# A change to a kernel

A Trainium2 kernel in raw Bass. Each change is traced through the code before it is run; then its result is given, and at the end why.

## The inputs

From the reference program:

~~~python
kernel_name = 'mk_perceiver_d2_seqx_r4_79e72f'
~~~

The reference program's inputs, by name, type and shape:

~~~text
x: float32 [1, 128, 512]
ctx_2048: float32 [1, 12544, 512]
mask_BxSx4224_bf0: bool [1, 128, 1056]
L0_xattn_W_fc: float32 [512, 512]
L0_xattn_b_fc: float32 [512]
L0_xattn_W_q: float32 [512, 512]
L0_xattn_b_q: float32 [512]
L0_xattn_W_k: float32 [512, 512]
L0_xattn_b_k: float32 [512]
L0_xattn_W_v: float32 [512, 512, 1, 1]
L0_xattn_b_v: float32 [512]
L0_attn_log_decay: float32 [16]
L0_attn_Wq: float32 [512, 512]
L0_attn_Wk: float32 [512, 512]
L0_attn_Wv: float32 [512, 512]
L0_attn_Wo: float32 [512, 512]
L0_attn_Wg1: float32 [512, 32]
L0_attn_Wg2: float32 [32, 512]
L0_attn_norm_w: float32 [512]
L0_ffn_gate_w: float32 [16, 512]
L0_ffn_w_gate: float32 [16, 512, 352]
L0_ffn_w_up: float32 [16, 512, 352]
L0_ffn_w_down: float32 [16, 352, 512]
L0_ffn_sw_gate: float32 [512, 704]
L0_ffn_sw_up: float32 [512, 704]
L0_ffn_sw_down: float32 [704, 512]
L1_xattn_wq: float32 [512, 512]
L1_xattn_wk: float32 [512, 512]
L1_xattn_wv: float32 [512, 512]
L1_xattn_wo: float32 [512, 512]
L1_attn_W_in: float32 [1024, 512]
L1_attn_W_out: float32 [512, 1024]
L1_attn_A_theta: float32 [2, 512, 16]
L1_attn_B_real: float32 [2, 512, 16]
L1_attn_B_imag: float32 [2, 512, 16]
L1_attn_C_real: float32 [2, 512, 16]
L1_attn_C_imag: float32 [2, 512, 16]
L1_attn_norm_w: float32 [512]
L1_ffn_w_up: float32 [1024, 512]
L1_ffn_w_down: float32 [512, 1024]
~~~

## The kernel

This version passes the check below. Parts that the changes do not touch are left out, as marked.

~~~python
from contextlib import ExitStack
import concourse.bass as bass
from concourse import mybir
ALU = mybir.AluOpType
ACT = mybir.ActivationFunctionType
AX = mybir.AxisListType
F32 = mybir.dt.float32
F32R = mybir.dt.float32r
BF16 = mybir.dt.bfloat16
P = 128
D = 512
KC = D // P
H = 16
DH = D // H
HG = 4
NG = H // HG
CT = 512
EPS = 1e-5
E = 16
TOPK = 4
I = 352
NE = E + 2
# ... lines 23 to 25 left out
I2 = 1024
MAGIC = 12582912.0
I32 = mybir.dt.int32
# ... lines 29 to 31 left out
def perceiver_kernel(nc, x_in, ctx_in, ctxT_in, WfcT_in, WqT_in, WkT_in, WvT_in, bcol_in, rows_in,
# ... lines 33 to 35 left out
    NTOK = ctx_in.shape[0]
    FULL = NTOK // CT
    TAIL = NTOK - FULL * CT
    NCH = FULL + 1
    assert TAIL % P == 0 and 0 < TAIL < CT and FULL % 2 == 0
    ctx = ExitStack()
    with ctx:
        def sb(name, shape, dt=F32):
            return ctx.enter_context(nc.sbuf_tensor(name, shape, dt))
        sems = {}
        def S(name):
            if name not in sems:
                sems[name] = ctx.enter_context(nc.semaphore(name))
            return sems[name]
        SC = [ctx.enter_context(nc.psum_tensor(f"scores{j}", [P, 512], F32)) for j in range(4)]
        TB = ctx.enter_context(nc.psum_tensor("turned", [P, 512], F32))
        PVB = ctx.enter_context(nc.psum_tensor("weighted", [P, 512], F32))
        GB = [ctx.enter_context(nc.psum_tensor(f"gemm{j}", [P, 512], F32)) for j in range(2)]
        BANKS = [*SC, TB, PVB, *GB]
        Wfc = [sb(f"wfc_{p}", [P, KC, D], F32R) for p in ("hi", "lo")]
        Wk = [sb(f"wk_{p}", [P, KC, D], F32R) for p in ("hi", "lo")]
        Wv = [sb(f"wv_{p}", [P, KC, D], F32R) for p in ("hi", "lo")]
        cx = [sb(f"ctx_{p}", [P, KC, CT], F32R) for p in ("hi", "lo")]
        sup = [sb(f"sup_{p}", [P, KC, CT], F32R) for p in ("hi", "lo")]
        kk = [sb(f"k_{p}", [P, NG, CT], F32R) for p in ("hi", "lo")]
# ... lines 61 to 64 left out
        def ar(at, *dims):
            n = 1
            for d in dims:
                n *= d
            assert at + n <= AR
            v = arena[:, at:at + n]
            if len(dims) == 2:
                v = v.rearrange("p (a b) -> p a b", a=dims[0])
            if len(dims) == 3:
                v = v.rearrange("p (a b c) -> p a b c", a=dims[0], b=dims[1])
            return v
# ... lines 76 to 83 left out
        ra = ar(12800, D)
        rb = ar(12288, D)
        w32 = {"k": ar(4096, KC, D), "v": ar(6144, KC, D), "fc": ar(8192, KC, D), "q": ar(10240, KC, D)}
        A_w = {"q": ar(0, KC, D), "k": ar(2048, KC, D), "v": ar(6144, KC, D), "o": ar(8704, KC, D)}
        A_g2 = arena[0:DH, 8192:8704]
        A_q, A_k, A_v, A_s = ar(10752, NG, P), ar(11264, NG, P), ar(11776, D), ar(12288, D)
        A_row = ar(12800, D)
        EW = 2 * KC * I + 3 * D
        e_gate = [ar(EW * i, KC, I) for i in range(3)]
        e_up = [ar(EW * i + KC * I, KC, I) for i in range(3)]
# ... lines 94 to 106 stand in the diff
        S_row, S_t = ar(14336, D), ar(13824, D)
# ... lines 108 to 114 stand in the diff
        xT = sb("xT", [P, KC, P])
        bcol = sb("bcol", [P, 3, KC])
        ldb = sb("log_decay", [P, H])
# ... lines 118 to 122 left out
        nb = [sb(f"nbias{i}", [P, H]) for i in range(2)]
# ... lines 124 to 129 left out
        diff = sb("distance", [P, P])
        low = sb("lower", [P, 16, 16])
        wt = sb("route", [P, NE])
        pr = sb("route_probs", [P, E])
        c1 = sb("cols", [P, H])
# ... lines 135 to 152 left out
        def ge(eng, sem, value):
            if isinstance(value, int) and value <= 0:
                return
            eng.wait_ge(sem, value)
# ... lines 157 to 169 left out
        def _(sp):
            def load(dst, src, name):
                sp.dma_start(dst, src).then_inc(S(name), 16)
            def load_w(dst, src, name):
                load(dst, src.rearrange("(c p) n -> p c n", p=P), name)
# ... lines 175 to 187 stand in the diff
            for r, part in enumerate((kk[0], kk[1], kk[0])):
# ... lines 189 to 225 left out
            sp.wait_ge(S("ctx_lo_ready"), NCH)
            load_w(A_w["q"], A_Wq, "a_wq")
            sp.wait_ge(S("sup_lo_ready"), KC * NCH)
            load_w(A_w["k"], A_Wk, "a_wk")
            sp.wait_ge(S("pv_done"), NG * FULL)
# ... lines 231 to 239 stand in the diff
                sp.dma_start(e_gate[i], one(eg_in).rearrange("(c p) n -> p c n", p=P)).then_inc(name, 16)
# ... lines 241 to 244 left out
            sp.wait_ge(S("a_projected"), 2)
# ... lines 246 to 252 stand in the diff
                    sp.wait_ge(S("down_done"), i * 3 + k + 1)
# ... lines 254 to 316 stand in the diff
                    .then_inc(S("ctx_lo_ready"), 1)
            def body(s, n_proj, n_att, n_prev, odd=None, n_next=CT):
                c = s + 1
                if n_proj:
                    for f in range(KC):
                        pool.wait_ge(S("sup_hi_ready"), KC * c + f + 1)
# ... lines 323 to 330 stand in the diff
            pool.wait_ge(S("decays_ready"), H)
            dv = decayT.rearrange("p j g c -> p (j g) c")
            pool.affine_select(out=dv, in_=dv, compare_op=ALU.is_ge, fill=0.0, base=0,
                               pattern=[[0, H], [1, P]], channel_multiplier=-1).then_inc(S("decays_masked"), 1)
# ... lines 335 to 337 left out
                body(i * 2 + 2, CT, CT, CT, 0)
# ... lines 339 to 367 stand in the diff
                        .then_inc(S("decays_ready"), 1)
            def evacuate(c, u, n):
                act.wait_ge(S("gemm_done"), NU * c + u + 1)
                bank = GB[u % 2]
                if u < 4:
                    ge(act, S("sup_lo_ready"), KC * (c - 1) + u + 1)
                    act.activation(sup32[:, u, 0:n], bank[:, 0:n], ACT.Relu,
                                   bias=bcol[:, 0, u:u + 1]).then_inc(S("unit_evacuated"), 1)
                elif u < 8:
# ... lines 377 to 381 left out
                    act.activation(kk[0][:, g, 0:n], bank[:, 0:n], ACT.Identity,
                                   bias=bcol[:, 2, g:g + 1]).then_inc(S("unit_evacuated"), 1)
                else:
                    t = u - 8
# ... lines 386 to 392 stand in the diff
                par = s % 2 if isinstance(s, int) else odd
                parity["c"] = 1 - par
                c = s + 1
                for g in range(NG):
                    first = isinstance(c, int) and c == 0
# ... lines 398 to 455 left out
            expert_turned(15, 0)
# ... lines 457 to 475 stand in the diff
        @block.tensor
        def _(pe):
# ... lines 478 to 481 left out
            pe.wait_ge(S("ident_ready"), 1)
# ... lines 483 to 500 left out
            def projection(c, u, n, order=None):
# ... lines 502 to 506 left out
                if u < 4:
# ... lines 508 to 512 left out
                    mms = [(bank[:, 0:n], Wfc[a][:, d, cols], cx[b][:, d, 0:n])
                           for d in range(KC) for a, b in ((0, 0), (0, 1), (1, 0))]
                elif u < 8:
                    cols = slice((u - 4) * P, (u - 3) * P)
# ... lines 517 to 530 stand in the diff
# ... lines 531 to 617 left out
            def product(bank, lhs, rhs, n=D):
                for c in range(KC):
                    last = pe.matmul(bank[:, 0:n], lhs[:, c, :], rhs[:, c, :], start=(c == 0), stop=(c == KC - 1))
                return last
            def product_T(bank, w, x):
                for m in range(KC):
                    for c in range(KC):
                        last = pe.matmul(bank[:, m * P:(m + 1) * P], w[:, c, m * P:(m + 1) * P], x[:, c, :],
                                         start=(c == 0), stop=(c == KC - 1))
                return last
# ... lines 628 to 631 left out
            product_T(SC[0], A_w["q"], xT[:]).then_inc(S("a_projected"), 1)
            pe.wait_ge(S("a_wk"), 16)
            product_T(SC[1], A_w["k"], xT[:]).then_inc(S("a_projected"), 1)
            pe.wait_ge(S("a_wv"), 16)
            product(SC[2], xT[:], A_w["v"]).then_inc(S("a_projected"), 1)
            pe.wait_ge(S("small_weights"), 32)
            for c in range(KC):
                last = pe.matmul(SC[3][0:DH, 0:P], A_g1[:, c, :], xT[:, c, :], start=(c == 0), stop=(c == KC - 1))
            last.then_inc(S("a_g1_done"), 1)
# ... lines 641 to 647 stand in the diff
                    rows = slice(DH * j, DH * j + DH)
                    last = pe.matmul(AB[j][:, g * P:(g + 1) * P], A_k[rows, g, :], A_q[rows, g, :],
# ... lines 650 to 656 stand in the diff
            last.then_inc(S("a_o_done"), 1)
# ... lines 658 to 664 stand in the diff
            pe.wait_ge(S("xT_ready"), 3)
            product(SC[3], xT[:], E_g[:], E).then_inc(S("logits_done"), 1)
            UB = [SC[3], PVB, GB[0]]
            def gate_up(e, k, n):
# ... lines 669 to 673 left out
                product(UB[k], xT[:], e_up[k], I).then_inc(S("gate_up_done"), 1)
# ... lines 675 to 703 left out
# ... lines 704 to 756 stand in the diff
            pe.wait_ge(S("c_wo"), 16)
            product(SC[2], xT[:], C_w["o"]).then_inc(S("c_out_done"), 1)
# ... lines 759 to 768 left out
            pe.wait_ge(S("s_wout"), 16)
# ... lines 770 to 772 left out
            def total(n):
# ... lines 774 to 798 stand in the diff
            last.then_inc(S("ffn_done"), 1)
        @block.vector
        def _(dve):
# ... lines 802 to 816 left out
            def layernorm(dst, src, name):
                link(dve.bn_stats(stat[:], src))
                link(dve.bn_aggr(mv[:], stat[:]))
# ... lines 820 to 827 stand in the diff
                    dve.wait_ge(S("dbg"), 16 * i)
            dve.memset(nb1[1][:], 1e30)
# ... lines 830 to 833 left out
# ... lines 834 to 845 stand in the diff
            dve.tensor_copy(xT[:], TB[:].rearrange("p (c n) -> p c n", c=KC)).then_inc(S("refT_ready"), 1)
            def ctx_hi(c, n):
                dve.wait_ge(S("ctx_loaded"), 16 * (c + 1))
                ge(dve, S("gemm_done"), NU * (c - 1) + 4)
# ... lines 850 to 856 stand in the diff
                dve.wait_ge(S("q_hi_ready"), NG)
                for m in range(NG):
                    dve.scalar_tensor_tensor(out=kk[1][:, m, 0:P], in0=SC[1][:, m * P:(m + 1) * P],
                                             scalar=bcol[:, 1, m:m + 1], in1=kk[0][:, m, 0:P],
                                             op0=ALU.add, op1=ALU.subtract).then_inc(S("q_lo_ready"), 1)
            def unit(c, u, n):
                if u < 4:
                    dve.wait_ge(S("unit_evacuated"), NU * c + u + 1)
                    dve.tensor_copy(sup[0][:, u, 0:n], sup32[:, u, 0:n]).then_inc(S("sup_hi_ready"), 1)
                elif u < 8:
                    g = u - 4
                    dve.wait_ge(S("unit_evacuated"), NU * c + u + 1)
                    dve.scalar_tensor_tensor(out=kk[1][:, g, 0:n], in0=GB[u % 2][:, 0:n],
                                             scalar=bcol[:, 2, g:g + 1], in1=kk[0][:, g, 0:n],
                                             op0=ALU.add, op1=ALU.subtract).then_inc(S("k_lo_ready"), 1)
# ... lines 872 to 937 left out
            def norm_and_turn(i, bank):
                layernorm(xn[:], xa[:], "xn_ready")
                dve.wait_ge(S("xn_turned"), i + 1)
                dve.tensor_copy(xT[:], bank[:].rearrange("p (c n) -> p c n", c=KC)).then_inc(S("xT_ready"), 1)
            def flat(v):
                return v.rearrange("p a b -> p (a b)")
            norm_and_turn(1, TB)
            def silu(dst, bank, n):
                dve.wait_ge(S("a_tanh"), n)
# ... lines 947 to 954 stand in the diff
                dj = flat(decayT[:, j, :, :])
# ... lines 956 to 961 left out
            link(dve.reduce_sum(c1[:], A_s.rearrange("p (h i) -> p h i", h=H), AX.X))
            link(dve.tensor_scalar(c1[:], c1[:], 1.0 / DH, EPS, ALU.mult, ALU.add))
# ... lines 964 to 976 stand in the diff
            link(dve.reduce_max(c1[:, 0:1], SC[3][:, 0:E], AX.X))
            dve.tensor_scalar(c1[:, 0:1], c1[:, 0:1], -1.0, None, ALU.mult).then_inc(S("route_nmax_ready"), 1)
# ... lines 979 to 997 left out
            def hidden(e, k):
                dve.wait_ge(S("mid_tanh"), e + 1)
                dve.tensor_scalar(mid[k], mid[k], 0.5, 0.5, ALU.mult, ALU.add).then_inc(S("mid_sigmoid"), 1)
# ... lines 1001 to 1009 left out
            dve.wait_ge(S("down_done"), NE)
# ... lines 1011 to 1024 stand in the diff
                dve.wait_ge(S("c_max_done"), c + 1)
                dve.scalar_tensor_tensor(out=nb1[odd][:], in0=q1[:], scalar=-SCALE1, in1=nb1[1 - odd][:],
                                         op0=ALU.mult, op1=ALU.min).then_inc(S("c_nbias_low"), 1)
# ... lines 1028 to 1036 stand in the diff
                dve.wait_ge(S("c_pv_done"), c + 1)
# ... lines 1038 to 1064 stand in the diff
            dve.wait_ge(S("s_xi_done"), 1)
# ... lines 1066 to 1070 left out
            link(dve.tensor_tensor(xa[:], xa[:], xn[:], ALU.add))
# ... lines 1072 to 1078 stand in the diff
            snapshot(5)
# ... lines 1080 to 1094 left out
            def quantize(n, name):
                y = had[1][:, 0:n]
                link(dve.tensor_reduce(q1[:], y, AX.X, ALU.max, apply_absolute_value=True))
                link(dve.tensor_scalar(q1[:], q1[:], 1e-5, None, ALU.max))
                link(dve.reciprocal(c1[:, 0:1], q1[:]))
                link(dve.tensor_scalar(c1[:, 0:1], c1[:, 0:1], 127.0, None, ALU.mult))
                link(dve.tensor_scalar(y, y, c1[:, 0:1], MAGIC, ALU.mult, ALU.add))
                link(dve.tensor_scalar(y, y, -MAGIC, 127.0, ALU.add, ALU.min))
                dve.tensor_scalar(y, y, -127.0, None, ALU.max).then_inc(S(name), 1)
            def ternary(w, parts, i, name):
                w2 = flat(w)
                link(dve.reciprocal(wri[:, i:i + 1], wsc[:, i:i + 1]))
                link(dve.tensor_scalar(w2, w2, wri[:, i:i + 1], MAGIC, ALU.mult, ALU.add))
                link(dve.tensor_scalar(w2, w2, -MAGIC, 1.0, ALU.add, ALU.min))
                for p, (dst, src) in enumerate(parts):
                    last = dve.tensor_scalar(dst, src, -1.0, None, ALU.max)
                last.then_inc(S(name), 1)
            def mean_abs(w, i, name):
# ... lines 1113 to 1116 left out
                link(dve.tensor_scalar(wsc[:, i:i + 1], SC[3][:, i:i + 1], 1.0 / (D * I2), 1e-5, ALU.mult, ALU.max))
# ... lines 1118 to 1129 stand in the diff
            for half in range(2):
                last = dve.tensor_scalar(had[1][:, half * D:(half + 1) * D], GB[half][:], c2[:, 0:1], 0.0,
                                         ALU.mult, ALU.max)
# ... lines 1133 to 1150 stand in the diff
    g = lambda name: np.ascontiguousarray(np.asarray(a[name]))
# ... lines 1152 to 1154 left out
    Wv = np.asarray(a["L0_xattn_W_v"]).reshape(D, D)
# ... lines 1156 to 1177 left out
def kernel(**inputs):
# ... lines 1179 to 1183 left out
    for name, a in _layout(inputs):
        arrays[f"in_{name}"] = a
        args.append(nc.dram_tensor(f"in_{name}", a.shape, _mybir.dt.from_np(a.dtype), kind="ExternalInput").ap())
# ... lines 1187 to 1190 left out
~~~

## The check

Each version is built for the chip and then run in the instruction-level simulator with its race detector on. The run must end, and the outputs must be finite and agree with the reference within bounds. A version can fail by a data race, a semaphore race, a deadlock, NaN or inf, wrong values, a read of memory that it has not written, or a refusal by the build. The simulator fills memory that was never written with NaN and refuses most reads of bytes that still belong to an earlier tile. The race detector takes semaphore waits and drains, with what follows from them, as order. Queue order serves between TensorE's matmuls and transposes, except in the row-tile case below; on another engine it does not order a compute instruction's write after an earlier compute instruction's read, whatever the distance. It also counts as data races, when nothing orders them, two engines on one PSUM bank and 32-partition quadrant, reads included; two matmuls from different row tiles of one tiling mode into one bank and quadrant; and two Pool instructions in which different Q7 cores both read or both write the same 16 partitions, the cores being counted from each operand's start partition. A wait on an engine's compute instruction covers its earlier compute instructions. Most reads of SBUF or PSUM bytes last written under another tensor's name are refused, padding included.

## Change 1, to the kernel above

~~~diff
--- before.py
+++ after.py
@@ -94,13 +94,14 @@
         e_down = [ar(EW * i + 2 * KC * I, 3, D) for i in range(3)]
         mid = [ar(3 * EW + I * i, I) for i in range(3)]
         midT = [ar(3 * EW + 3 * I + 3 * P * i, 3, P) for i in range(3)]
-        C_w = {"q": ar(0, KC, D), "k": ar(2048, KC, D), "v": ar(4352, KC, D), "o": ar(6400, KC, D)}
-        C_ctx = [ar(0, KC, D), ar(2048, KC, D)]
-        C_ctxT = [ar(8704, KC, CT), ar(10752, KC, CT)]
-        C_v, C_k = ar(4352, D), ar(4864, KC, P)
+        C_w = {"q": ar(0, KC, D), "k": ar(8704, KC, D), "v": ar(10752, KC, D), "o": ar(8704, KC, D)}
+        C_ctx = [ar(6400, KC, D), ar(0, KC, D)]
+        C_ctxT = [ar(2048, KC, CT), ar(4352, KC, CT)]
         C_p = [ar(12800, CT), ar(13312, CT)]
-        C_pT = [ar(13824, CT), ar(14336, CT)]
-        C_q = ar(14848, KC, P)
+        C_v, C_q, C_k = ar(13824, D), ar(14336, KC, P), ar(14848, KC, P)
+        C_Tparts, C_parts = [cx, Wfc], [sup, Wk]
+        C_pparts = [[kk[x][:, i, :] for x in range(2)] for i in range(2)]
+        C_qparts = [Wv[x][:, :, 0:P] for x in range(2)]
         S_b, S_c = ar(5376, 2, NC8, DS), ar(5632, 2, NC8, DS)
         S_in, S_out = ar(8704, KC, I2), ar(0, NC8, D)
         S_y = ar(12800, NC8, P)
@@ -108,7 +109,6 @@
         U32, D32 = ar(4096, KC, I2), ar(8704, NC8, D)
         had = [ar(12800, I2), ar(13824, I2)]
         ident = sb("ident", [P, P])
-        identb = sb("identb", [P, P], BF16)
         ones = sb("ones", [P, P])
         xa = sb("xa", [P, D])
         xn = sb("xn", [P, D])
@@ -175,13 +175,13 @@
             load(xa[:], x_in, "x_loaded")
             load_w(w32["fc"], WfcT_in, "wfc_loaded")
             load_w(ctx32, ctxT_in[:, 0:CT], "ctx_loaded")
-            load(ra, rows_in[0, :].partition_broadcast(P), "bfc_row_loaded")
-            load(bcol[:], bcol_in, "bcol_loaded")
+            load(ra, rows_in[0, :].partition_broadcast(P), "biases_loaded")
+            load(bcol[:], bcol_in, "biases_loaded")
             load_w(w32["q"], WqT_in, "wq_loaded")
             load_w(w32["k"], WkT_in, "wk_loaded")
             load_w(w32["v"], WvT_in, "wv_loaded")
-            load(rb, rows_in[1, :].partition_broadcast(P), "bv_row_loaded")
-            load(ldb[:], ld_in.partition_broadcast(P), "ld_loaded")
+            load(rb, rows_in[1, :].partition_broadcast(P), "bv_decay_loaded")
+            load(ldb[:], ld_in.partition_broadcast(P), "bv_decay_loaded")
             sp.wait_ge(S("q_hi_ready"), NG)
             sp.wait_ge(S("q_lo_ready"), NG)
             qs = qstack[:].rearrange("p (g j) n -> p g j n", j=HG)
@@ -231,9 +231,9 @@
             load_w(A_w["v"], A_Wv, "a_wv")
             sp.wait_ge(S("weighted_read"), NCH)
             load(A_g2, A_Wg2, "a_g2")
-            load_w(A_w["o"], A_Wo, "a_wo")
+            load_w(A_w["o"], A_Wo, "a_out_weights")
             sp.wait_ge(S("rescaled"), NCH)
-            load(A_row, rows_in[2, :].partition_broadcast(P), "a_row")
+            load(A_row, rows_in[2, :].partition_broadcast(P), "a_out_weights")
             def load_expert(e, i):
                 one = (lambda w: w[e]) if isinstance(e, int) else (lambda w: w[bass.ds(e, 1)].squeeze(0))
                 name = S(f"expert_loaded{i}")
@@ -246,7 +246,7 @@
             load_expert(0, 0)
             sp.wait_ge(S("a_gate_done"), 1)
             load_expert(1, 1)
-            sp.wait_ge(S("x2_ready"), 1)
+            sp.wait_ge(S("x_ready"), 1)
             load_expert(2, 2)
             with sp.Fori(0, NE // 3 - 1) as i:
                 for k in range(3):
@@ -254,63 +254,67 @@
                     load_expert(i * 3 + (k + 3), k)
             sp.wait_ge(S("down_done"), NE - 2)
             load_w(C_w["q"], C_wqT, "c_wq")
+            load_w(C_ctxT[0], ctxT_in[:, 0:CT], "c_ctxT_loaded0")
+            sp.wait_ge(S("down_done"), NE - 1)
+            load_w(C_ctxT[1], ctxT_in[:, CT:2 * CT], "c_ctxT_loaded1")
+            load_w(C_ctx[0], ctx_in[0:CT, :], "c_ctx_loaded0")
+            sp.wait_ge(S("down_done"), NE)
             load_w(C_w["k"], C_wkT, "c_wk")
-            sp.wait_ge(S("down_done"), NE - 1)
             load_w(C_w["v"], C_wvT, "c_wv")
-            load_w(C_w["o"], C_woT, "c_wo")
-            sp.wait_ge(S("down_done"), NE)
+            sp.wait_ge(S("c_projected"), 1)
+            load_w(C_ctx[1], ctx_in[CT:2 * CT, :], "c_ctx_loaded1")
             def load_ctx(c, n, odd):
                 at = c * CT
                 sl = slice(at, at + n) if isinstance(at, int) else bass.ds(at, n)
-                ge(sp, S("c_scores_done"), c - 1)
+                sp.wait_ge(S("c_ctxT_lo"), c - 1)
                 sp.dma_start(C_ctxT[odd][:, :, 0:n], ctxT_in[:, sl].rearrange("(c p) n -> p c n", p=P))\
                     .then_inc(S(f"c_ctxT_loaded{odd}"), 16)
-                ge(sp, S("c_pv_done"), c - 1)
-                if isinstance(c, int) and c == 0:
-                    sp.wait_ge(S("c_qkv_done"), 1)
+                sp.wait_ge(S("c_ctx_lo"), c - 1)
                 sp.dma_start(C_ctx[odd][:, 0:n // P, :], ctx_in[sl, :].rearrange("(t p) d -> p t d", p=P))\
                     .then_inc(S(f"c_ctx_loaded{odd}"), 16)
-            load_ctx(0, CT, 0)
-            load_ctx(1, CT, 1)
-            load(S_b, S_B, "s_bc")
-            load(S_c, S_C, "s_bc")
-            with sp.Fori(0, (FULL - 2) // 2) as i:
-                load_ctx(i * 2 + 2, CT, 0)
-                load_ctx(i * 2 + 3, CT, 1)
+            load_ctx(2, CT, 0)
+            load_ctx(3, CT, 1)
+            sp.wait_ge(S("c_projected"), 2)
+            load_w(C_w["o"], C_woT, "c_wo")
+            with sp.Fori(0, (FULL - 4) // 2) as i:
+                load_ctx(i * 2 + 4, CT, 0)
+                load_ctx(i * 2 + 5, CT, 1)
             load_ctx(FULL, TAIL, 0)
+            sp.wait_ge(S("c_ctxT_lo"), NCH)
+            sp.wait_ge(S("c_ctx_lo"), NCH)
             sp.wait_ge(S("c_scores_done"), NCH)
+            load_w(S_out, S_WoutT, "s_wout")
+            load(S_b, S_B, "s_small")
+            load(S_c, S_C, "s_small")
+            sp.wait_ge(S("c_out_done"), 1)
             load_w(S_in, S_WinT, "s_win")
-            sp.wait_ge(S("c_pv_done"), NCH)
-            load_w(S_out, S_WoutT, "s_wout")
-            load(S_row, rows_in[3, :].partition_broadcast(P), "s_row")
-            sp.wait_ge(S("x4_ready"), 1)
+            load(S_row, rows_in[3, :].partition_broadcast(P), "s_small")
+            sp.wait_ge(S("x_ready"), 2)
             sp.wait_ge(S("coef_ready"), 1)
             load_w(U32, up_in, "up_loaded")
             sp.wait_ge(S("s_xi_done"), 1)
             load_w(D32, down_in, "down_loaded")
-            sp.wait_ge(S("x6_ready"), 1)
+            sp.wait_ge(S("x_ready"), 3)
             sp.dma_start(out, xa[:]).then_inc(S("stored"), 16)
             sp.wait_ge(S("stored"), 16)
         @block.gpsimd
         def _(pool):
-            pool.memset(ident[:], 0.0).then_inc(S("ident_zero"), 1)
-            pool.wait_ge(S("ident_zero"), 1)
+            pool.memset(ident[:], 0.0).then_inc(S("pool_linked"), 1)
+            pool.wait_ge(S("pool_linked"), 1)
             pool.affine_select(out=ident[:], in_=ident[:], compare_op=ALU.not_equal, fill=1.0, base=0,
                                pattern=[[-1, P]], channel_multiplier=1).then_inc(S("ident_ready"), 1)
-            pool.iota(diff[:].bitcast(I32), pattern=[[1, P]], base=0, channel_multiplier=-1).then_inc(S("iota_ready"), 1)
-            pool.wait_ge(S("iota_ready"), 1)
-            pool.tensor_copy(diff[:], diff[:].bitcast(I32)).then_inc(S("distance_float"), 1)
-            pool.wait_ge(S("distance_float"), 1)
+            pool.iota(diff[:].bitcast(I32), pattern=[[1, P]], base=0, channel_multiplier=-1).then_inc(S("pool_linked"), 1)
+            pool.wait_ge(S("pool_linked"), 2)
+            pool.tensor_copy(diff[:], diff[:].bitcast(I32)).then_inc(S("pool_linked"), 1)
+            pool.wait_ge(S("pool_linked"), 3)
             pool.tensor_scalar(diff[:], diff[:], 0.0, None, ALU.max).then_inc(S("distance_ready"), 1)
-            pool.memset(ones[:], 1.0).then_inc(S("ones_ready"), 1)
-            pool.memset(low[:], 1.0).then_inc(S("low_ones"), 1)
-            pool.wait_ge(S("low_ones"), 1)
+            pool.memset(ones[:], 1.0)
+            pool.memset(low[:], 1.0).then_inc(S("pool_linked"), 1)
+            pool.wait_ge(S("pool_linked"), 4)
             pool.affine_select(out=low[:], in_=low[:], compare_op=ALU.is_gt, fill=0.0, base=0,
                                pattern=[[1, 16], [-1, 16]], channel_multiplier=0).then_inc(S("low_ready"), 1)
-            pool.wait_ge(S("ident_ready"), 1)
-            pool.tensor_copy(identb[:], ident[:]).then_inc(S("identb_ready"), 1)
-            pool.wait_ge(S("wk_hi_ready"), 1)
-            pool.tensor_tensor(Wk[1][:], w32["k"], Wk[0][:], ALU.subtract).then_inc(S("wk_lo_ready"), 1)
+            pool.wait_ge(S("w_hi_ready"), 2)
+            pool.tensor_tensor(Wk[1][:], w32["k"], Wk[0][:], ALU.subtract).then_inc(S("w_lo_ready"), 1)
             def ctx_lo(c, n):
                 pool.wait_ge(S("ctx_hi_ready"), c + 1)
                 pool.tensor_tensor(cx[1][:, :, 0:n], ctx32[:, :, 0:n], cx[0][:, :, 0:n], ALU.subtract)\
@@ -323,8 +327,8 @@
                         pool.tensor_tensor(sup[1][:, f, 0:n_proj], sup32[:, f, 0:n_proj], sup[0][:, f, 0:n_proj],
                                            ALU.subtract).then_inc(S("sup_lo_ready"), 1)
                     if isinstance(c, int) and c == 0:
-                        pool.wait_ge(S("wv_hi_ready"), 1)
-                        pool.tensor_tensor(Wv[1][:], w32["v"], Wv[0][:], ALU.subtract).then_inc(S("wv_lo_ready"), 1)
+                        pool.wait_ge(S("w_hi_ready"), 3)
+                        pool.tensor_tensor(Wv[1][:], w32["v"], Wv[0][:], ALU.subtract).then_inc(S("w_lo_ready"), 1)
                     if n_next:
                         ctx_lo(c + 1, n_next)
             body(-1, CT, 0, 0)
@@ -339,29 +343,42 @@
             body(FULL - 3, CT, CT, CT)
             body(FULL - 2, CT, CT, CT, n_next=TAIL)
             body(FULL - 1, TAIL, CT, CT, n_next=0)
-            if dbg is not None:
-                for n in range(len(dbg)):
-                    pool.wait_ge(S(f"snap{n + 1}"), 1)
-                    pool.dma_start(dbg[n], xa[:]).then_inc(S("dbg"), 16)
+            def pool_snap(n):
+                if dbg is not None and len(dbg) >= n:
+                    pool.wait_ge(S(f"snap{n}"), 1)
+                    pool.dma_start(dbg[n - 1], xa[:]).then_inc(S("dbg"), 16)
+            pool_snap(1)
+            pool_snap(2)
+            pool_snap(3)
+            def c_ctxT_lo(c, n, odd):
+                pool.wait_ge(S("c_ctxT_hi"), c + 1)
+                pool.tensor_tensor(C_Tparts[odd][1][:, :, 0:n], C_ctxT[odd][:, :, 0:n], C_Tparts[odd][0][:, :, 0:n],
+                                   ALU.subtract).then_inc(S("c_ctxT_lo"), 1)
+            with pool.Fori(0, FULL // 2) as i:
+                c_ctxT_lo(i * 2, CT, 0)
+                c_ctxT_lo(i * 2 + 1, CT, 1)
+            c_ctxT_lo(FULL, TAIL, 0)
+            pool_snap(4)
+            pool_snap(5)
         @block.scalar
         def _(act):
             act.wait_ge(S("wfc_loaded"), 16)
-            act.activation(Wfc[0][:], w32["fc"], ACT.Copy).then_inc(S("wfc_hi_ready"), 1)
+            act.activation(Wfc[0][:], w32["fc"], ACT.Copy).then_inc(S("w_hi_ready"), 1)
             act.wait_ge(S("ctx_loaded"), 16)
             act.activation(cx[0][:], ctx32, ACT.Copy).then_inc(S("ctx_hi_ready"), 1)
             act.wait_ge(S("wk_loaded"), 16)
-            act.activation(Wk[0][:], w32["k"], ACT.Copy).then_inc(S("wk_hi_ready"), 1)
-            act.wait_ge(S("bcol_loaded"), 16)
+            act.activation(Wk[0][:], w32["k"], ACT.Copy).then_inc(S("w_hi_ready"), 1)
+            act.wait_ge(S("biases_loaded"), 32)
             def wv_hi():
                 act.wait_ge(S("wv_loaded"), 16)
-                act.activation(Wv[0][:], w32["v"], ACT.Copy).then_inc(S("wv_hi_ready"), 1)
+                act.activation(Wv[0][:], w32["v"], ACT.Copy).then_inc(S("w_hi_ready"), 1)
             def q_hi():
                 act.wait_ge(S("q_done"), 1)
                 for m in range(NG):
                     act.activation(kk[0][:, m, 0:P], SC[1][:, m * P:(m + 1) * P], ACT.Identity,
                                    bias=bcol[:, 1, m:m + 1]).then_inc(S("q_hi_ready"), 1)
             def decays():
-                act.wait_ge(S("ld_loaded"), 16)
+                act.wait_ge(S("bv_decay_loaded"), 32)
                 act.wait_ge(S("distance_ready"), 1)
                 for h in range(H):
                     act.activation(decayT[:, h % HG, h // HG, :], diff[:], ACT.Exp, scale=ldb[:, h:h + 1])\
@@ -386,7 +403,7 @@
                     if not unit_live(u, n):
                         return
                     if isinstance(c, int) and c <= 1:
-                        act.wait_ge(S("wk_lo_ready" if c == 0 else "wv_lo_ready"), 1)
+                        act.wait_ge(S("w_lo_ready"), c + 1)
                     ge(act, S("pv_done"), NG * (c - 1))
                     act.activation(vv_of(c)[:, t, :], bank[:, :], ACT.Copy).then_inc(S("unit_evacuated"), 1)
             def body(s, n_proj, n_att, n_prev, odd=None):
@@ -457,19 +474,47 @@
             expert_tanh(17, 2)
             expert_turned(16, 1)
             expert_turned(17, 2)
-            def attend(c, n, odd, first=False):
+            def c_ctxT_hi(c, n, odd, fills):
+                act.wait_ge(S(f"c_ctxT_loaded{odd}"), fills * 16)
+                ge(act, S("c_scores_done"), c - 1)
+                act.activation(C_Tparts[odd][0][:, :, 0:n], C_ctxT[odd][:, :, 0:n], ACT.Copy)\
+                    .then_inc(S("c_ctxT_hi"), 1)
+            def c_ctx_hi(c, n, odd, fills):
+                act.wait_ge(S(f"c_ctx_loaded{odd}"), fills * 16)
+                ge(act, S("c_pv_done"), c - 1)
+                act.activation(C_parts[odd][0][:, 0:n // P, :], C_ctx[odd][:, 0:n // P, :], ACT.Copy)\
+                    .then_inc(S("c_ctx_hi"), 1)
+            def attend(c, n, odd):
                 act.wait_ge(S("c_nbias_ready"), c + 1)
                 ge(act, S("c_turn_done"), c - 1)
                 act.activation(C_p[odd][:, 0:n], SC[odd][:, 0:n], ACT.Exp, bias=nb1[odd][:], scale=SCALE1,
                                accum_out=lc1[odd][:]).then_inc(S("c_exp_done"), 1)
                 act.activation(f1[odd][:], df1[:], ACT.Exp).then_inc(S("c_factor_ready"), 1)
+            act.wait_ge(S("down_done"), NE)
+            c_ctxT_hi(0, CT, 0, 1)
+            act.wait_ge(S("c_projected"), 1)
+            act.activation(C_qparts[0], SC[2][:].rearrange("p (c n) -> p c n", c=KC), ACT.Copy)\
+                .then_inc(S("c_q_hi"), 1)
+            c_ctxT_hi(1, CT, 1, 1)
+            c_ctx_hi(0, CT, 0, 1)
             attend(0, CT, 0)
+            c_ctxT_hi(2, CT, 0, 2)
+            c_ctx_hi(1, CT, 1, 1)
             attend(1, CT, 1)
+            c_ctxT_hi(3, CT, 1, 2)
+            c_ctx_hi(2, CT, 0, 2)
             attend(2, CT, 0)
             with act.Fori(0, FULL // 2 - 2) as i:
+                c_ctxT_hi(i * 2 + 4, CT, 0, i + 3)
+                c_ctx_hi(i * 2 + 3, CT, 1, i + 2)
                 attend(i * 2 + 3, CT, 1)
+                c_ctxT_hi(i * 2 + 5, CT, 1, i + 3)
+                c_ctx_hi(i * 2 + 4, CT, 0, i + 3)
                 attend(i * 2 + 4, CT, 0)
+            c_ctxT_hi(FULL, TAIL, 0, FULL // 2 + 1)
+            c_ctx_hi(FULL - 1, CT, 1, FULL // 2)
             attend(FULL - 1, CT, 1)
+            c_ctx_hi(FULL, TAIL, 0, FULL // 2 + 1)
             attend(FULL, TAIL + P, 0)
             act.wait_ge(S("s_out_done"), 1)
             act.activation(S_t, SC[2][:], ACT.Square, accum_out=c1[:, 0:1]).then_inc(S("s_squares"), 1)
@@ -517,14 +562,14 @@
                     if u == 4:
                         pe.wait_ge(S("sup_hi_ready"), KC * (c + 1) - 1)
                         if isinstance(c, int) and c == 0:
-                            pe.wait_ge(S("wk_lo_ready"), 1)
+                            pe.wait_ge(S("w_lo_ready"), 1)
                     mms = [(bank[:, 0:n], Wk[a][:, d, cols], sup[b][:, d, 0:n])
                            for ds in (range(KC - 1), (KC - 1,)) for a, b in ((0, 0), (1, 0)) for d in ds]
                     mms += [(bank[:, 0:n], Wk[0][:, d, cols], sup[1][:, d, 0:n]) for d in range(KC)]
                 else:
                     cols = slice((u - 8) * P, (u - 7) * P)
                     if u == 8 and isinstance(c, int) and c == 0:
-                        pe.wait_ge(S("wv_lo_ready"), 1)
+                        pe.wait_ge(S("w_lo_ready"), 2)
                     mms = [(bank[:, :], sup[a][:, d, cols], Wv[b][:, d, :])
                            for d in range(KC) for a, b in ((0, 0), (0, 1), (1, 0))]
                 which = range(12) if order is None else range(6 * order, 6 * order + 6)
@@ -641,7 +686,7 @@
             pe.wait_ge(S("a_g1T_ready"), 1)
             pe.wait_ge(S("a_g2"), 16)
             pe.matmul(TB[:], A_g1T[:], A_g2, start=True, stop=True).then_inc(S("a_gate_done"), 1)
-            pe.wait_ge(S("a_k_ready"), 1)
+            pe.wait_ge(S("a_silu_done"), 1)
             AB = [GB[0], GB[1], PVB, SC[3]]
             for g in range(NG):
                 for j in range(HG):
@@ -650,7 +695,7 @@
                                      start=True, stop=True)
             last.then_inc(S("a_scores_done"), 1)
             pe.wait_ge(S("a_decayed"), HG)
-            pe.wait_ge(S("a_v_ready"), 1)
+            pe.wait_ge(S("a_silu_done"), 2)
             for h in range(H):
                 last = pe.matmul(SC[1][:, h * DH:(h + 1) * DH], decayT[:, h % HG, h // HG, :],
                                  A_v[:, h * DH:(h + 1) * DH], start=True, stop=True)
@@ -658,7 +703,7 @@
             pe.wait_ge(S("a_normed"), 1)
             turn4(SC[2], xn[:], "a_turned")
             pe.wait_ge(S("a_oT_ready"), 1)
-            pe.wait_ge(S("a_wo"), 16)
+            pe.wait_ge(S("a_out_weights"), 32)
             product(TB, xT[:], A_w["o"]).then_inc(S("a_out_done"), 1)
             pe.wait_ge(S("xn_ready"), 3)
             turn4(SC[0], xn[:], "xn_turned")
@@ -704,53 +749,62 @@
             turn4(TB, xn[:], "xn_turned")
             pe.wait_ge(S("xT_ready"), 4)
             pe.wait_ge(S("c_wq"), 16)
-            product_T(SC[0], C_w["q"], xT[:]).then_inc(S("c_q_done"), 1)
-            pe.wait_ge(S("c_wk"), 16)
-            product_T(SC[1], C_w["k"], xT[:]).then_inc(S("c_k_done"), 1)
-            pe.wait_ge(S("c_wv"), 16)
-            product(SC[2], xT[:], C_w["v"]).then_inc(S("c_qkv_done"), 1)
-            pe.wait_ge(S("c_qkv_ready"), 3)
-            def c_scores(c, n, odd, fills):
-                pe.wait_ge(S(f"c_ctxT_loaded{odd}"), fills * 16)
+            product_T(SC[2], C_w["q"], xT[:]).then_inc(S("c_projected"), 1)
+            TT = [TB, GB[0]]
+            VB = [PVB, GB[1]]
+            THREE = ((0, 0), (1, 0), (0, 1))
+            def c_scores(c, n, odd):
+                pe.wait_ge(S("c_ctxT_lo"), c + 1)
                 ge(pe, S("c_exp_done"), c - 1)
-                for d in range(KC):
-                    last = pe.matmul(SC[odd][:, 0:n], C_q[:, d, :], C_ctxT[odd][:, d, 0:n],
-                                     start=(d == 0), stop=(d == KC - 1))
                 if n < CT:
+                    pe.wait_ge(S("c_qkv_ready"), 3)
                     for d in range(KC):
-                        last = pe.matmul(SC[odd][:, n:n + P], C_q[:, d, :], C_k[:, d, :],
-                                         start=(d == 0), stop=(d == KC - 1))
+                        pe.matmul(SC[odd][:, n:n + P], C_q[:, d, :], C_k[:, d, :],
+                                  start=(d == 0), stop=(d == KC - 1))
+                for i, (a, b) in enumerate(THREE):
+                    for d in range(KC):
+                        last = pe.matmul(SC[odd][:, 0:n], C_qparts[a][:, d, :], C_Tparts[odd][b][:, d, 0:n],
+                                         start=(i == 0 and d == 0), stop=(i == 2 and d == KC - 1))
                 last.then_inc(S("c_scores_done"), 1)
-            def c_values(c, n, odd, fills):
+            def c_turn(c, n, odd):
                 nt = n // P + (1 if n < CT else 0)
                 pe.wait_ge(S("c_exp_done"), c + 1)
                 ge(pe, S("c_pT_ready"), c - 1)
                 for t in range(nt):
                     last = pe.transpose(TT[odd][:, t * P:(t + 1) * P], C_p[odd][:, t * P:(t + 1) * P], ident[:])
                 last.then_inc(S("c_turn_done"), 1)
+            def c_values(c, n, odd):
                 pe.wait_ge(S("c_pT_ready"), c + 1)
-                pe.wait_ge(S(f"c_ctx_loaded{odd}"), fills * 16)
+                pe.wait_ge(S("c_ctx_lo"), c + 1)
                 ge(pe, S("c_summed"), c - 1)
-                for t in range(nt):
-                    v = C_ctx[odd][:, t, :] if t < n // P else C_v
-                    last = pe.matmul(VB[odd][:], C_pT[odd][:, t * P:(t + 1) * P], v, start=(t == 0), stop=(t == nt - 1))
+                mms = [(C_pparts[odd][a][:, t * P:(t + 1) * P], C_parts[odd][b][:, t, :])
+                       for a, b in THREE for t in range(n // P)]
+                if n < CT:
+                    mms.append((diff[:], C_v))
+                for i, (l, r) in enumerate(mms):
+                    last = pe.matmul(VB[odd][:], l, r, start=(i == 0), stop=(i == len(mms) - 1))
                 last.then_inc(S("c_pv_done"), 1)
-            TT = [TB, GB[0]]
-            VB = [PVB, GB[1]]
-            def c_pair(c, fills):
-                c_scores(c + 1, CT, 1, fills)
-                c_values(c, CT, 0, fills)
-                c_scores(c + 2, CT, 0, fills + 1)
-                c_values(c + 1, CT, 1, fills)
-            c_scores(0, CT, 0, 1)
-            c_pair(0, 1)
+            def c_chunk(c, odd):
+                c_turn(c, CT, odd)
+                c_scores(c + 1, CT, 1 - odd)
+                c_values(c, CT, odd)
+            pe.wait_ge(S("c_q_parts"), 1)
+            c_scores(0, CT, 0)
+            pe.wait_ge(S("c_wk"), 16)
+            product_T(SC[3], C_w["k"], xT[:]).then_inc(S("c_projected"), 1)
+            pe.wait_ge(S("c_wv"), 16)
+            pe.wait_ge(S("c_qkv_ready"), 1)
+            product(SC[2], xT[:], C_w["v"]).then_inc(S("c_projected"), 1)
+            for c in range(3):
+                c_chunk(c, c % 2)
             with pe.Fori(0, FULL // 2 - 2) as i:
-                c_pair(i * 2 + 2, i + 2)
-            c_scores(FULL - 1, CT, 1, FULL // 2)
-            c_values(FULL - 2, CT, 0, FULL // 2)
-            c_scores(FULL, TAIL, 0, FULL // 2 + 1)
-            c_values(FULL - 1, CT, 1, FULL // 2)
-            c_values(FULL, TAIL, 0, FULL // 2 + 1)
+                c_chunk(i * 2 + 3, 1)
+                c_chunk(i * 2 + 4, 0)
+            c_turn(FULL - 1, CT, 1)
+            c_scores(FULL, TAIL, 0)
+            c_values(FULL - 1, CT, 1)
+            c_turn(FULL, TAIL, 0)
+            c_values(FULL, TAIL, 0)
             pe.wait_ge(S("c_normed"), 1)
             turn4(SC[1], xn[:], "c_o_turned")
             pe.wait_ge(S("c_oT_ready"), 1)
@@ -774,25 +828,25 @@
                 pe.wait_ge(S("abs_sums"), n + 1)
                 pe.matmul(SC[3][:, n:n + 1], ones[:], wab[:, n:n + 1], start=True, stop=True)\
                     .then_inc(S("abs_total"), 1)
-            pe.wait_ge(S("up_quantized"), 1)
+            pe.wait_ge(S("quantized"), 1)
             for c in range(KC):
                 last = pe.transpose(SC[0][:, c * P:(c + 1) * P], had[1][:, c * P:(c + 1) * P], ident[:])
-            last.then_inc(S("up_turned"), 1)
+            last.then_inc(S("quantized_turned"), 1)
             total(0)
-            pe.wait_ge(S("up_qT_ready"), 1)
-            pe.wait_ge(S("up_ternary"), 1)
+            pe.wait_ge(S("qT_ready"), 1)
+            pe.wait_ge(S("ternary_ready"), 1)
             for half in range(2):
                 for c in range(KC):
                     last = pe.matmul(GB[half][:], cx[0][:, c, 0:P], Wfc[half][:, c, :],
                                      start=(c == 0), stop=(c == KC - 1))
             last.then_inc(S("up_done"), 1)
-            pe.wait_ge(S("down_quantized"), 1)
+            pe.wait_ge(S("quantized"), 2)
             for m in range(NC8):
                 last = pe.transpose(SC[m // 4][:, (m % 4) * P:(m % 4 + 1) * P], had[1][:, m * P:(m + 1) * P], ident[:])
-            last.then_inc(S("down_turned"), 1)
+            last.then_inc(S("quantized_turned"), 1)
             total(1)
-            pe.wait_ge(S("down_qT_ready"), 1)
-            pe.wait_ge(S("down_ternary"), 1)
+            pe.wait_ge(S("qT_ready"), 2)
+            pe.wait_ge(S("ternary_ready"), 2)
             for m in range(NC8):
                 last = pe.matmul(TB[:], sup[m // 4][:, m % 4, 0:P], Wk[m // 4][:, m % 4, :],
                                  start=(m == 0), stop=(m == NC8 - 1))
@@ -820,8 +874,7 @@
                 link(dve.tensor_scalar(mv[:, 1:2], mv[:, 1:2], EPS, None, ALU.add))
                 inverse_sqrt(rstd[:], mv[:, 1:2])
                 dve.tensor_scalar(dst, src, mv[:, 0:1], rstd[:, 0:1], ALU.subtract, ALU.mult).then_inc(S(name), 1)
-            for b, v in ((nb[1], 1e30),):
-                dve.memset(b[:], v).then_inc(S("nbias_start"), 1)
+            dve.memset(nb[1][:], 1e30)
             def snapshot(i):
                 if dbg is not None and len(dbg) >= i:
                     dve.memset(q1[:], 0.0).then_inc(S(f"snap{i}"), 1)
@@ -834,12 +887,12 @@
             layernorm(xn[:], xa[:], "xn_ready")
             dve.wait_ge(S("xn_turned"), 1)
             dve.tensor_copy(xT[:], TB[:].rearrange("p (c n) -> p c n", c=KC)).then_inc(S("xT_ready"), 1)
-            dve.wait_ge(S("wfc_hi_ready"), 1)
+            dve.wait_ge(S("w_hi_ready"), 1)
             dve.tensor_tensor(Wfc[1][:], w32["fc"], Wfc[0][:], ALU.subtract).then_inc(S("wfc_lo_ready"), 1)
             dve.wait_ge(S("ctx_hi_ready"), 1)
             dve.tensor_tensor(cx[1][:], ctx32, cx[0][:], ALU.subtract).then_inc(S("ctx_lo_ready"), 1)
             dve.wait_ge(S("ref_done"), 1)
-            dve.wait_ge(S("bfc_row_loaded"), 16)
+            dve.wait_ge(S("biases_loaded"), 32)
             link(dve.tensor_tensor(xn[:], SC[0][:], ra, ALU.add))
             dve.tensor_scalar(xn[:], xn[:], 0.0, None, ALU.max).then_inc(S("ref_ready"), 1)
             dve.wait_ge(S("ref_turned"), 1)
@@ -850,7 +903,7 @@
                 dve.tensor_copy(cx[0][:, :, 0:n], ctx32[:, :, 0:n]).then_inc(S("ctx_hi_ready"), 1)
             dve.wait_ge(S("ref_ready"), 1)
             link(dve.tensor_tensor(xa[:], xa[:], xn[:], ALU.add))
-            dve.wait_ge(S("bv_row_loaded"), 16)
+            dve.wait_ge(S("bv_decay_loaded"), 32)
             link(dve.tensor_tensor(xa[:], xa[:], rb, ALU.add))
             dve.memset(oT, 0.0)
             def q_lo():
@@ -947,8 +1000,8 @@
                 link(dve.tensor_scalar(dst, dst, 0.5, 0.5, ALU.mult, ALU.add))
                 return dve.tensor_tensor(dst, dst, bank[:], ALU.mult)
             link(silu(flat(A_q), SC[0], 1))
-            silu(flat(A_k), SC[1], 2).then_inc(S("a_k_ready"), 1)
-            silu(A_v, SC[2], 3).then_inc(S("a_v_ready"), 1)
+            silu(flat(A_k), SC[1], 2).then_inc(S("a_silu_done"), 1)
+            silu(A_v, SC[2], 3).then_inc(S("a_silu_done"), 1)
             dve.wait_ge(S("a_scores_done"), 1)
             dve.wait_ge(S("decays_masked"), 1)
             for j, bank in enumerate((GB[0], GB[1], PVB, SC[3])):
@@ -964,13 +1017,13 @@
             inverse_sqrt(c2[:], c1[:])
             x3 = xn[:].rearrange("p (h i) -> p h i", h=H)
             link(dve.tensor_tensor(x3, x3, c2[:].unsqueeze(2).broadcast_to([P, H, DH]), ALU.mult))
-            dve.wait_ge(S("a_row"), 16)
+            dve.wait_ge(S("a_out_weights"), 32)
             dve.tensor_tensor(xn[:], xn[:], A_row, ALU.mult).then_inc(S("a_normed"), 1)
             dve.wait_ge(S("a_turned"), 1)
             dve.tensor_copy(xT[:], SC[2][:].rearrange("p (c n) -> p c n", c=KC)).then_inc(S("a_oT_ready"), 1)
             dve.wait_ge(S("a_out_done"), 1)
             link(dve.tensor_tensor(xa[:], xa[:], TB[:], ALU.add))
-            dve.memset(c1[:, 0:1], 0.0).then_inc(S("x2_ready"), 1)
+            dve.memset(c1[:, 0:1], 0.0).then_inc(S("x_ready"), 1)
             snapshot(2)
             norm_and_turn(2, SC[0])
             dve.wait_ge(S("logits_done"), 1)
@@ -1011,14 +1064,17 @@
             link(dve.tensor_tensor(xa[:], xa[:], GB[1][:], ALU.add))
             snapshot(3)
             norm_and_turn(3, TB)
-            dve.wait_ge(S("c_q_done"), 1)
-            dve.tensor_copy(flat(C_q), SC[0][:]).then_inc(S("c_qkv_ready"), 1)
-            dve.wait_ge(S("c_qkv_done"), 1)
-            dve.tensor_copy(flat(C_k), SC[1][:]).then_inc(S("c_qkv_ready"), 1)
-            dve.tensor_copy(C_v, SC[2][:]).then_inc(S("c_qkv_ready"), 1)
+            dve.wait_ge(S("c_q_hi"), 1)
+            dve.tensor_tensor(C_qparts[1], SC[2][:].rearrange("p (c n) -> p c n", c=KC), C_qparts[0],
+                              ALU.subtract).then_inc(S("c_q_parts"), 1)
+            dve.tensor_copy(flat(C_q), SC[2][:]).then_inc(S("c_qkv_ready"), 1)
             link(dve.memset(xn[:], 0.0))
             TT = [TB, GB[0]]
             VB = [PVB, GB[1]]
+            def c_ctx_lo(c, n, odd):
+                dve.wait_ge(S("c_ctx_hi"), c + 1)
+                dve.tensor_tensor(C_parts[odd][1][:, 0:n // P, :], C_ctx[odd][:, 0:n // P, :],
+                                  C_parts[odd][0][:, 0:n // P, :], ALU.subtract).then_inc(S("c_ctx_lo"), 1)
             def running_max(c, n, odd):
                 dve.wait_ge(S("c_scores_done"), c + 1)
                 dve.reduce_max(q1[:], SC[odd][:, 0:n], AX.X).then_inc(S("c_max_done"), 1)
@@ -1028,9 +1084,16 @@
                 dve.wait_ge(S("c_nbias_low"), c + 1)
                 ge(dve, S("c_factor_ready"), c)
                 dve.tensor_tensor(df1[:], nb1[odd][:], nb1[1 - odd][:], ALU.subtract).then_inc(S("c_nbias_ready"), 1)
-            def summed(c, n, odd):
+            def turned(c, n, odd):
                 dve.wait_ge(S("c_turn_done"), c + 1)
-                dve.tensor_copy(C_pT[odd][:, 0:n], TT[odd][:, 0:n]).then_inc(S("c_pT_ready"), 1)
+                hi, lo = C_pparts[odd]
+                dve.tensor_copy(hi[:, 0:n], TT[odd][:, 0:n]).then_inc(S("c_pT_hi"), 1)
+                dve.wait_ge(S("c_pT_hi"), c + 1)
+                last = dve.tensor_tensor(lo[:, 0:n], TT[odd][:, 0:n], hi[:, 0:n], ALU.subtract)
+                if n < CT:
+                    last = dve.tensor_copy(diff[:], TT[odd][:, n:n + P])
+                last.then_inc(S("c_pT_ready"), 1)
+            def summed(c, odd):
                 dve.wait_ge(S("c_factor_ready"), c + 1)
                 dve.scalar_tensor_tensor(out=ls1[:], in0=ls1[:], scalar=f1[odd][:], in1=lc1[odd][:],
                                          op0=ALU.mult, op1=ALU.add)
@@ -1038,27 +1101,37 @@
                 dve.scalar_tensor_tensor(out=xn[:], in0=xn[:], scalar=f1[odd][:], in1=VB[odd][:],
                                          op0=ALU.mult, op1=ALU.add).then_inc(S("c_summed"), 1)
                 dve.wait_ge(S("c_summed"), c + 1)
+            def c_chunk(c, odd):
+                turned(c, CT, odd)
+                running_max(c + 1, CT, 1 - odd)
+                c_ctx_lo(c + 1, CT, 1 - odd)
+                summed(c, odd)
             running_max(0, CT, 0)
-            with dve.Fori(0, (FULL - 2) // 2) as i:
-                running_max(i * 2 + 1, CT, 1)
-                summed(i * 2, CT, 0)
-                running_max(i * 2 + 2, CT, 0)
-                summed(i * 2 + 1, CT, 1)
-            running_max(FULL - 1, CT, 1)
-            summed(FULL - 2, CT, 0)
+            c_ctx_lo(0, CT, 0)
+            dve.wait_ge(S("c_projected"), 2)
+            dve.tensor_copy(flat(C_k), SC[3][:]).then_inc(S("c_qkv_ready"), 1)
+            dve.wait_ge(S("c_projected"), 3)
+            dve.tensor_copy(C_v, SC[2][:]).then_inc(S("c_qkv_ready"), 1)
+            c_chunk(0, 0)
+            with dve.Fori(0, FULL // 2 - 1) as i:
+                c_chunk(i * 2 + 1, 1)
+                c_chunk(i * 2 + 2, 0)
+            turned(FULL - 1, CT, 1)
             running_max(FULL, TAIL + P, 0)
-            summed(FULL - 1, CT, 1)
-            summed(FULL, TAIL + P, 0)
+            c_ctx_lo(FULL, TAIL, 0)
+            summed(FULL - 1, 1)
+            turned(FULL, TAIL, 0)
+            summed(FULL, 0)
             link(dve.reciprocal(ls1[:], ls1[:]))
             dve.tensor_scalar(xn[:], xn[:], ls1[:], None, ALU.mult).then_inc(S("c_normed"), 1)
             dve.wait_ge(S("c_o_turned"), 1)
             dve.tensor_copy(xT[:], SC[1][:].rearrange("p (c n) -> p c n", c=KC)).then_inc(S("c_oT_ready"), 1)
             dve.wait_ge(S("c_out_done"), 1)
             link(dve.tensor_tensor(xa[:], xa[:], SC[2][:], ALU.add))
-            dve.memset(c1[:, 0:1], 0.0).then_inc(S("x4_ready"), 1)
+            dve.memset(c1[:, 0:1], 0.0).then_inc(S("x_ready"), 1)
             snapshot(4)
             norm_and_turn(4, TB)
-            dve.wait_ge(S("s_bc"), 32)
+            dve.wait_ge(S("s_small"), 48)
             link(dve.tensor_tensor(S_b, S_b, S_c, ALU.mult))
             link(dve.tensor_tensor(S_b[:, 0, :, :], S_b[:, 0, :, :], S_b[:, 1, :, :], ALU.subtract))
             dve.reduce_sum(coef[:], S_b[:, 0, :, :], AX.X).then_inc(S("coef_ready"), 1)
@@ -1072,7 +1145,7 @@
             dve.wait_ge(S("s_squares"), 1)
             link(dve.tensor_scalar(c1[:, 0:1], c1[:, 0:1], 1.0 / D, F32_EPS, ALU.mult, ALU.add))
             inverse_sqrt(c2[:, 0:1], c1[:, 0:1])
-            dve.wait_ge(S("s_row"), 16)
+            dve.wait_ge(S("s_small"), 48)
             link(dve.scalar_tensor_tensor(out=xn[:], in0=SC[2][:], scalar=c2[:, 0:1], in1=S_row,
                                           op0=ALU.mult, op1=ALU.mult))
             link(dve.tensor_tensor(xa[:], xa[:], xn[:], ALU.add))
@@ -1118,12 +1191,12 @@
             layernorm(xn[:], xa[:], "xn_ready")
             dve.wait_ge(S("xn_ready"), 6)
             hadamard(xn[:], D)
-            quantize(D, "up_quantized")
-            dve.wait_ge(S("up_turned"), 1)
+            quantize(D, "quantized")
+            dve.wait_ge(S("quantized_turned"), 1)
             dve.tensor_copy(cx[0][:, :, 0:P], SC[0][:].rearrange("p (c n) -> p c n", c=KC))\
-                .then_inc(S("up_qT_ready"), 1)
+                .then_inc(S("qT_ready"), 1)
             mean_abs(U32, 0, "up_loaded")
-            ternary(U32, [(Wfc[i][:], U32[:, :, i * D:(i + 1) * D]) for i in range(2)], 0, "up_ternary")
+            ternary(U32, [(Wfc[i][:], U32[:, :, i * D:(i + 1) * D]) for i in range(2)], 0, "ternary_ready")
             link(dve.tensor_tensor(c2[:, 0:1], q1[:], wsc[:, 0:1], ALU.mult))
             link(dve.tensor_scalar(c2[:, 0:1], c2[:, 0:1], 1.0 / 127.0, None, ALU.mult))
             dve.wait_ge(S("up_done"), 1)
@@ -1133,18 +1206,18 @@
             link(last)
             link(dve.tensor_tensor(U32[:, 0, :], had[1], had[1], ALU.mult))
             hadamard(U32[:, 0, :], I2)
-            quantize(I2, "down_quantized")
-            dve.wait_ge(S("down_turned"), 1)
+            quantize(I2, "quantized")
+            dve.wait_ge(S("quantized_turned"), 2)
             for half in range(2):
                 last = dve.tensor_copy(sup[half][:, :, 0:P], SC[half][:].rearrange("p (c n) -> p c n", c=KC))
-            last.then_inc(S("down_qT_ready"), 1)
+            last.then_inc(S("qT_ready"), 1)
             mean_abs(D32, 1, "down_loaded")
-            ternary(D32, [(Wk[i][:], D32[:, KC * i:KC * i + KC, :]) for i in range(2)], 1, "down_ternary")
+            ternary(D32, [(Wk[i][:], D32[:, KC * i:KC * i + KC, :]) for i in range(2)], 1, "ternary_ready")
             link(dve.tensor_tensor(c2[:, 0:1], q1[:], wsc[:, 1:2], ALU.mult))
             link(dve.tensor_scalar(c2[:, 0:1], c2[:, 0:1], 1.0 / 127.0, None, ALU.mult))
             dve.wait_ge(S("ffn_done"), 1)
             dve.scalar_tensor_tensor(out=xa[:], in0=TB[:], scalar=c2[:, 0:1], in1=xa[:],
-                                     op0=ALU.mult, op1=ALU.add).then_inc(S("x6_ready"), 1)
+                                     op0=ALU.mult, op1=ALU.add).then_inc(S("x_ready"), 1)
 def _layout(a):
     import numpy as np
     t = lambda name: np.ascontiguousarray(np.asarray(a[name]).T)
~~~

### Trace

1. Hunks in order.
 - Arena map: C_w, C_ctx, C_ctxT, C_v, C_q and C_k move. The new operand pairs alias cx, Wfc, sup, Wk, kk and Wv.
 - `identb` is removed.
 - SP: `biases_loaded`, `bv_decay_loaded`, `a_out_weights`, `s_small` and `x_ready` merge older semaphores. The loads of the cross-attention phase are reordered.
 - Pool: `pool_linked` replaces four names and `w_lo_ready` replaces two. A `c_ctxT_lo` loop is added.
 - ACT: `w_hi_ready`; `c_ctxT_hi` and `c_ctx_hi` are placed around `attend`.
 - PE: q goes to SC[2], k to SC[3], v to SC[2]; three-product scores and values; `c_turn` is split out.
 - DVE: q parts, `c_ctx_lo`, `turned` with `c_pT_hi`, a new chunk order; FFN semaphores merged.

2. Arena against the experts. EW = 2·4·352 + 1536 = 4352, so the slots start at 0, 4352 and 8704, and the last ends at 13056. Experts 15, 16 and 17 use slots 0, 1 and 2. `down_done` ≥ 16 precedes q (0–2048) and C_ctxT[0] (2048–4096). ≥ 17 precedes C_ctxT[1] (4352–6400) and C_ctx[0] (6400–8448). ≥ 18 precedes k (8704–10752) and v (10752–12800). C_ctx[1] (0–2048) waits `c_projected` ≥ 1, after q is read. C_k ends at 15360, exactly where the old C_q ended. No load lands early.

3. Can "o" at 8704 overwrite k too soon? `sp.wait_ge(S("c_projected"), 2)` follows k's product, since PE increments for q, then k, then v. S_in at 8704–12800 waits `c_out_done`. S_out (0–4096), S_b and S_c (from 5376) wait both lo counts at NCH. S_row at 14336 overlies C_q and comes after `c_out_done`. These close.

4. Merged DMA semaphores: could a wait pass on a mixture of completions? The waits are 32, 32, 32 and 48, the full totals of two, two, two and three DMAs. The Trainium skill's DMA page says only the full count means all data landed, and these are the full counts. Does S_row, loaded after `c_out_done`, hold DVE in a cycle? DVE's first `s_small` wait stands after its own wait on `c_out_done`, and SP needs nothing later from DVE before that load. No cycle.

5. Merged compute semaphores. `w_hi_ready` rises on ACT as fc, k, v. DVE waits 1, Pool waits 2 and 3. `w_lo_ready` rises on Pool as k, v; PE waits 1 and 2, ACT waits c+1 = 1 and 2. `x_ready` rises only on DVE. `quantized`, `quantized_turned`, `qT_ready` and `ternary_ready` each have one incrementing engine and are read as 1 then 2. `pool_linked` reaches 1 to 4, with each wait before the next linked write. The memset of `ones` has no increment, but Pool's later `w_lo_ready` increments cover it before `total`.

6. Removed names: `identb` and `nbias_start` have no printed use left; lines left out cannot be checked here. The memset of nb[1] precedes later linked DVE work.

7. Are the aliased operands free? ACT runs `act.wait_ge(S("down_done"), NE)` before writing cx[0]. PE had read cx, sup, Wfc, Wk, Wv and the k data long before. The Pool and DVE reads of the hi parts were consumed by PE through `ctx_lo_ready`, `sup_lo_ready` and `k_lo_ready`. Pool's lo writes follow `c_ctxT_hi`, DVE's follow `c_ctx_hi`. Every read names the tensor just written, at widths n or n//P.

8. First trips.
 - SC[2] gets q; ACT writes hi (`c_q_hi`), DVE writes lo (`c_q_parts`) and copies C_q (`c_qkv_ready` 1).
 - PE scores(0) needs `c_ctxT_lo` ≥ 1, which needs only ACT's hi(0).
 - k goes into SC[3]. v into SC[2] waits `c_qkv_ready` ≥ 1, so both readers of the bank are done.
 - DVE does running_max(0), ctx_lo(0), then the C_k and C_v copies.
 - ACT does T_hi(1), ctx_hi(0), attend(0). All advance.

9. Deadlock in trips 0 to 3? ACT T_hi(2) needs the second fill of C_ctxT[0]. SP's load_ctx(2) needs `c_ctxT_lo` ≥ 1: met. ACT ctx_hi(1) needs the first fill only. attend(1) needs running_max(1), hence scores(1), hence lo(1) with T_hi(1) already issued. SP load_ctx(3) needs `c_ctxT_lo` ≥ 2, and `c_ctx_lo` ≥ 2 for its second part, which DVE produces in chunk 0 after running_max(1). ctx_hi(2) needs `c_pv_done` ≥ 1: PE values(0) follows scores(1) and needs pT(0) and ctx_lo(0). attend(2) needs scores(2), with T_hi(2) already done. No ring.

10. Middle trip, ACT i = 0: T_hi(4) with fills 3 (chunks 0, 2, 4); its load needs `c_ctxT_lo` ≥ 3 and SP past `c_ctx_lo` ≥ 2. It also needs scores_done ≥ 3, made in PE chunk 1. ctx_hi(3) has fills 2 (chunks 1, 3) and pv_done ≥ 2. Then attend(3) needs scores(3), whose T_hi(3) is earlier. T_hi(5) has fills 3; SP reaches its load past `c_ctx_lo` ≥ 3, from DVE chunk 1. Progress holds.

11. Ends. The ACT loop covers attend 3…FULL−2. PE chunks 0–2 plus FULL−4 more reach FULL−2. The DVE loop covers 1…FULL−2. SP covers 4…FULL−1, then FULL. Pool covers 0…FULL−1, then FULL. Fills for FULL−1 and FULL are FULL/2 and FULL/2+1, as written.

12. Overwrites in the ring.
 - T_hi(c) waits scores_done ≥ c−1, so scores(c−2) is read.
 - ctx_hi(c) waits pv_done ≥ c−1.
 - C_p waits turn_done ≥ c−1; TT waits pT_ready ≥ c−1; VB waits summed ≥ c−1; SC[odd] waits exp_done ≥ c−1.
 - The kk write in `turned(c)` waits turn(c), which follows values(c−1) on PE.
 - nb1[odd] was read by the previous df1 on the same DVE. `dve.wait_ge(S("c_pT_hi"), c + 1)` stands between, before each later running_max, and covers that read.
 - df1 waits `c_factor_ready`. The lo subtraction reads hi after its own wait.

13. Is the tail arithmetic right? scores(FULL) first runs a complete fp32 group into columns n:n+P, then opens columns 0:n with start. The Trainium skill says first_mm clears bits, not data, so the finished columns survive. The pT tail goes to `diff`, whose ACT readers ended before `decays_masked`, which DVE awaited. The values append `(diff[:], C_v)`, both F32; the rest are F32R pairs. hi·hi, lo·hi and hi·lo keep nearly fp32 accuracy.

14. Legality: Pool touches SBUF only, DVE reads at most one PSUM tensor per instruction, and outputs of 512 columns fit a bank. Banks GB and PVB hold expert results that DVE read before `xT_ready` ≥ 4.

15. The riskiest new access is ACT's refill of cx and Wfc beside Pool and PE; `ge(act, S("c_scores_done"), c - 1)` closes it, as PE had waited Pool's lo. No fault was found; left-out uses of removed names remain the residual risk. The forecast is a pass.

Verdict before the run: it passes the check (chance of passing: 83 in 100).

### Result

The version passed the check.

## Why change 1 passed

A near version failed with a data race:

~~~text
PsumBankConflict: PSUM bank conflict (core 0): PE WRITE(scores2) and the earlier DVE READ(scores2) both use PSUM bank 2, partitions 0-31, and nothing orders them: the earlier instruction is DVE instruction #1770 and engine PE is only synchronized with DVE instructions through #1769.
Prior Instruction I-5698 : DVE TensorCopy out=[dt.float32@arena_set+14336:[[15360, 128], [1, 512]]] in=[dt.float32@scores2_set:[[512, 128], [1, 512]]]  update:S[c_qkv_ready]++1
[cut]
~~~

From that version to this one:

~~~diff
--- before.py
+++ after.py
@@ -344,4 +344,11 @@
             body(FULL - 2, CT, CT, CT, n_next=TAIL)
             body(FULL - 1, TAIL, CT, CT, n_next=0)
+            def pool_snap(n):
+                if dbg is not None and len(dbg) >= n:
+                    pool.wait_ge(S(f"snap{n}"), 1)
+                    pool.dma_start(dbg[n - 1], xa[:]).then_inc(S("dbg"), 16)
+            pool_snap(1)
+            pool_snap(2)
+            pool_snap(3)
             def c_ctxT_lo(c, n, odd):
                 pool.wait_ge(S("c_ctxT_hi"), c + 1)
@@ -352,8 +359,6 @@
                 c_ctxT_lo(i * 2 + 1, CT, 1)
             c_ctxT_lo(FULL, TAIL, 0)
-            if dbg is not None:
-                for n in range(len(dbg)):
-                    pool.wait_ge(S(f"snap{n + 1}"), 1)
-                    pool.dma_start(dbg[n], xa[:]).then_inc(S("dbg"), 16)
+            pool_snap(4)
+            pool_snap(5)
         @block.scalar
         def _(act):
@@ -789,4 +794,5 @@
             product_T(SC[3], C_w["k"], xT[:]).then_inc(S("c_projected"), 1)
             pe.wait_ge(S("c_wv"), 16)
+            pe.wait_ge(S("c_qkv_ready"), 1)
             product(SC[2], xT[:], C_w["v"]).then_inc(S("c_projected"), 1)
             for c in range(3):
~~~

Bank SC[2] is the tight place. The q product fills it. ACT copies it into `C_qparts[0]`, DVE subtracts into `C_qparts[1]` with `c_q_parts`, and DVE then copies it again by `dve.tensor_copy(flat(C_q), SC[2][:])` with `c_qkv_ready`. PE later writes v into the same bank.

PE's wait on `c_q_parts` covers the subtraction and, through DVE's wait on `c_q_hi`, ACT's read. It does not cover the later C_q copy. The other PE waits up to v do not reach that copy either. In this version `pe.wait_ge(S("c_qkv_ready"), 1)` stands before the v product and closes it.

The near version lacks that line. Its message names the copy: a TensorCopy from scores2 to `arena_set+14336`, which is C_q, updating `c_qkv_ready`, as DVE #1770, with PE synchronized only through #1769 (likely the `c_q_parts` subtraction). The conflicting PE write is likely v's first matmul.

The deciding rule is the check's own: two engines on one bank and quadrant need an order. The PSUM page agrees, calling such overlap a hardware error. The other difference, the Pool snapshots moved between loops, matters only with `dbg` set; nothing shown says that case was run.

The trace in hindsight. The forecast was right. Step 8 decided it: it names v's reuse of SC[2] and the wait `c_qkv_ready` ≥ 1, the exact line the near version lacks. Steps 9 to 11 recount correctly: fills 3 for chunks 4 and 5, and every loop ending at FULL−2 or FULL−1 as stated. Step 15 named the refill of cx and Wfc as the riskiest access, though the near version broke at step 8's place. Step 6 rested on left-out lines for `identb` and `nbias_start`; the pass settles that doubt for the build. The moved Pool snapshots were not traced, and their `dbg` case stays open.

To carry over. When a product is moved into a PSUM bank whose earlier contents have several readers, list every reader and check that the writer's waits cover each of them, not just the one whose result it needs.
